# A change to a kernel

A Trainium2 kernel in raw Bass. Each change is traced through the code before it is run; then its result is given, and at the end why.

## The inputs

From the reference program:

~~~python
kernel_name = 'mk_gnn_resnorm_d2_gnn_r8_6b7390'
~~~

The reference program's inputs, by name, type and shape:

~~~text
x: float32 [1250, 512]
src: int32 [21250]
dst: int32 [21250]
edge_weight: float32 [21250]
node_vec1: float32 [1250, 1]
L0_gnn_f_w1: float32 [64, 16]
L0_gnn_f_b1: float32 [16]
L0_gnn_f_w2: float32 [16, 16]
L0_gnn_f_b2: float32 [16]
L0_gnn_s1_w: float32 [4, 16, 512]
L0_gnn_s1_b: float32 [4, 512]
L0_gnn_b1_w: float32 [4, 16, 512]
L0_gnn_b1_b: float32 [4, 512]
L0_gnn_wq: float32 [4, 512, 512]
L0_gnn_bq: float32 [4, 512]
L0_gnn_wk: float32 [4, 512, 512]
L0_gnn_bk: float32 [4, 512]
L0_gnn_wv: float32 [4, 512, 512]
L0_gnn_bv: float32 [4, 512]
L0_gnn_wo: float32 [4, 512, 512]
L0_gnn_bo: float32 [4, 512]
L0_gnn_s2_w: float32 [4, 16, 512]
L0_gnn_s2_b: float32 [4, 512]
L0_gnn_b2_w: float32 [4, 16, 512]
L0_gnn_b2_b: float32 [4, 512]
L0_gnn_m_w1: float32 [4, 512, 512]
L0_gnn_m_b1: float32 [4, 512]
L0_gnn_m_w2: float32 [4, 512, 512]
L0_gnn_m_b2: float32 [4, 512]
L1_gnn_weight: float32 [512, 512]
~~~

## The kernel

This version passes the check below. Parts that the changes do not touch are left out, as marked.

~~~python
from contextlib import ExitStack
import concourse.bass as bass
from concourse import mybir
ALU = mybir.AluOpType
ACT = mybir.ActivationFunctionType
AX = mybir.AxisListType
F32 = mybir.dt.float32
F32R = mybir.dt.float32r
BF16 = mybir.dt.bfloat16
F16 = mybir.dt.float16
I32 = mybir.dt.int32
P = 128
N = 1250
NT = -(-N // P)
NP = NT * P
LAST = N - (NT - 1) * P
D = 512
KT = D // P
H = 4
DH = D // H
LAYERS = 4
C16 = 16
FREQS = 32
EPS = 1e-5
SCALE = float(DH) ** -0.5
ABSENT = -1e30
E = 21250
GK = 3
GE = GK * P
NG = -(-E // GE)
# ... lines 31 to 34 left out
AHEAD = SBUFS - 1
UNROLL_G = 2 * CHUNK_G
ET = NG * GK
FULL_G = E // GE
TAIL_E = E - FULL_G * GE
GROUPS = NT // 2
# ... lines 41 to 46 stand in the diff
BIG = 3.0e38
COND_PART = (0, 0, 0, 1, 1, 2)
WEIGHT_PART = (0, 1, 2, 0, 1, 0)
START = NT
CW_TAIL = 2 * NT * N - (4 * NP + 2 * KT * NP + 4 * NP)
# ... lines 52 to 55 left out
WT_ROUNDS = ((0, 4), (4, 8), (8, NT))
# ... lines 57 to 65 left out
assert H * NT % LBUFS == 0
QKO = KT
MLP1 = QKO + 3 * H
MLP2 = MLP1 + KT
JOBS = ("v0", "v1", "qk0", "v2", "v3", "qk1", "v4", "v5", "qk2", "v6", "v7", "qk3", "v8", "qk4", "v9")
PER = dict(
    cond_ready=2 * NT, stats_ready=2 * NT, rstd_ready=2 * NT, y_ready=2 * NT, y_turned=2 * NT,
# ... lines 73 to 82 stand in the diff
    bias_cur=1,
)
def build(nc, T, out):
    ctx = ExitStack()
    with ctx:
        def sb(name, shape, dt, c=ctx):
            return c.enter_context(nc.sbuf_tensor(name, shape, dt))
        def sem(name):
            return ctx.enter_context(nc.semaphore(name))
        w_dram = nc.dram_tensor("w_table", [NT, P, N], F32).ap()
        l_dram = nc.dram_tensor("l_table", [NT, P, N], F32).ap()
        w_stack = nc.dram_tensor("w_stack", [SLOTS, C16, CKINDS, LAYERS, D], BF16).ap()
# ... lines 95 to 101 stand in the diff
        bn = sb("bn", [P, 2, 6], F32)
        mv = sb("mv", [P, 2 * NT, 2], F32)
        rs = sb("rs", [P, 2 * NT], F32)
        tiny = sb("tiny", [P, 1], F32)
# ... lines 106 to 112 stand in the diff
        fcol = sb("fcol", [64, 3], F32)
        fcol_i = sb("fcol_i", [64, 1], I32)
        oT_hi = sb("oT_hi", [P, PAIR], F32R)
        oT_lo = sb("oT_lo", [P, PAIR], F32R)
        with ExitStack() as prep:
            row_raw = sb("row_raw", [KINDS + CKINDS * C16, LAYERS * D], F32, prep)
            row_part = [sb(f"row_part{i}", [KINDS + CKINDS * C16, LAYERS * D], BF16, prep) for i in range(2)]
        with ExitStack() as fin:
            lw_hi = sb("lw_hi", [P, KT, D], F32R, fin)
            lw_lo = sb("lw_lo", [P, KT, D], F32R, fin)
        piece = sb("piece", [P, 2, D], F32)
        wqk_hi = sb("wqk_hi", [P, 2, KT, DH], F32R)
        wqk_lo = sb("wqk_lo", [P, 2, KT, DH], F32R)
        wo_hi = sb("wo_hi", [P, D], F32R)
        wo_lo = sb("wo_lo", [P, D], F32R)
        with ExitStack() as prep:
            with ExitStack() as late:
                cpart = [sb(f"cpart{i}", [C16, NP], BF16, late) for i in range(3)]
# ... lines 131 to 137 left out
        with ExitStack() as tables:
            CW = sb("CW", [P, 2, NT, N], F32, tables)
# ... lines 140 to 185 left out
        with ExitStack() as fin:
            z_hi = sb("z_hi", [P, NT, D], F32R, fin)
            z_lo = sb("z_lo", [P, NT, D], F32R, fin)
        v_hi = sb("v_hi", [P, NT, D], F32R)
        v_lo = sb("v_lo", [P, NT, D], F32R)
        with ExitStack() as start_of_layer:
            wv_hi = sb("wv_hi", [P, KT, D], F32R, start_of_layer)
            wv_lo = sb("wv_lo", [P, KT, D], F32R, start_of_layer)
        with ExitStack() as fin:
            lw_raw = sb("lw_raw", [P, KT, D], F32, fin)
# ... lines 196 to 200 left out
        with ExitStack() as start_of_layer:
            y1 = sb("y1", [P, 3, D], F32, start_of_layer)
        prob = sb("prob", [P, 3, NP], F32)
        ps = ctx.enter_context(nc.psum_tensor("ps", [P, 8 * 512], F32))
        def bank(b, lo=0, hi=512):
# ... lines 206 to 212 stand in the diff
        cond_raw, cond_hi, cond_parts, cstack_in, iota_set = (sem(n) for n in ("cond_raw", "cond_hi", "cond_parts", "cstack_in", "iota_set"))
        table_zero, edges_ready, edges_turned, eplan = (sem(n) for n in ("table_zero", "edges_ready", "edges_turned", "eplan"))
        flag_read = sem("flag_read")
        a_dist, a_onehot = sem("a_dist"), sem("a_onehot")
        e_win, e_parts, e_onehot, e_sum, e_added, e_chain = (sem(n) for n in ("e_win", "e_parts", "e_onehot", "e_sum", "e_added", "e_chain"))
        g_chain, g_onehot, g_sum, g_added = (sem(n) for n in ("g_chain", "g_onehot", "g_sum", "g_added"))
        tables_done, w_stored, mask_in, mask_ln, mask_done = (sem(n) for n in ("tables_done", "w_stored", "mask_in", "mask_ln", "mask_done"))
        x0_in = sem("x0_in")
        l_stored = sem("l_stored")
        l_in = [sem(f"l_in{i}") for i in range(LBUFS)]
        lw_in, lw_turned, lw_hi_done, lw_split = (sem(n) for n in ("lw_in", "lw_turned", "lw_hi_done", "lw_split"))
        fchain, fstats, frstd, x1_ready, x1_turned, x1_hi, x1_split = (sem(n) for n in ("fchain", "fstats", "frstd", "x1_ready", "x1_turned", "x1_hi", "x1_split"))
        fvar, x0_bn = sem("fvar"), sem("x0_bn")
        pool_passed, dve_passed, act_passed = sem("pool_passed"), sem("dve_passed"), sem("act_passed")
        z_ready, z_hi_done, z_split, pad_zero = (sem(n) for n in ("z_ready", "z_hi_done", "z_split", "pad_zero"))
        wt_in = [sem(f"wt_in{i}") for i in range(3)]
        wt_turned, wt_hi_done, wt_split, agg_ready, agg_added, res_ready = (sem(n) for n in ("wt_turned", "wt_hi_done", "wt_split", "agg_ready", "agg_added", "res_ready"))
        stored = [sem(f"stored{i}") for i in range(2)]
# ... lines 231 to 237 left out
        def nt(t):
            return slice(t * P, (t + 1) * P)
# ... lines 240 to 257 left out
        def piece_parts(n):
            raw = piece[:, n % 2, :]
            if n < QKO:
                return raw, wv_hi[:, n, :], wv_lo[:, n, :]
            if n >= MLP1:
                which, t = divmod(n - MLP1, KT)
                return raw, mw_hi[which][:, t, :], mw_lo[which][:, t, :]
            what = (n - QKO) % 3
            if what == 2:
                return raw, wo_hi[:], wo_lo[:]
            return raw.rearrange("p (t n) -> p t n", t=KT), wqk_hi[:, what], wqk_lo[:, what]
# ... lines 269 to 274 left out
        def _(sp):
            for s in counted:
                sp.sem_inc(s, START)
            sp.wait_ge(pre_set, 1)
            sp.dma_start(sin_a[:, 0:N], T["node_vec1"].rearrange("n o -> o n").broadcast_to([64, N])).then_inc(noise_in, 16)
            sp.dma_start(f_w1[:], T["L0_gnn_f_w1"]).then_inc(f_in, 16)
            sp.dma_start(f_b1[:, 0:1], T["L0_gnn_f_b1"].rearrange("(c o) -> c o", o=1)).then_inc(f_in, 16)
            sp.wait_ge(pre_set, 2)
            sp.dma_start(f_w2[0:C16, :], T["L0_gnn_f_w2"]).then_inc(f_in, 16)
            sp.dma_start(f_w2[32:33, :], T["L0_gnn_f_b2"].rearrange("(o c) -> o c", o=1)).then_inc(f_in, 16)
            sp.wait_ge(pre_set, 4)
            rows = FULL_G * GE
            for dst, src in ((src_i[:], T["src"]), (dst_i[:], T["dst"]), (ef[:, 3, :], T["edge_weight"])):
                sp.dma_start(dst[0:FULL_G, :], src[0:rows].rearrange("(g e) -> g e", e=GE)).then_inc(edge_in, 16)
                sp.dma_start(dst[FULL_G:NG, 0:TAIL_E], src[rows:E].rearrange("(o e) -> o e", o=1)).then_inc(edge_in, 16)
            sp.dma_start(dst_i[FULL_G:NG, TAIL_E:GE],
                         T["dst"][E - (GE - TAIL_E):E].rearrange("(o e) -> o e", o=1)).then_inc(edge_in, 16)
            for i, name in enumerate(("L0_gnn_bq", "L0_gnn_bk", "L0_gnn_m_b1")):
                rows = slice(i * LAYERS * KT, (i + 1) * LAYERS * KT)
                sp.dma_start(bias_rows[rows, :], T[name].rearrange("l (t p) -> (l t) p", p=P)).then_inc(bias_in, 16)
            for k, name in enumerate(("s1_b", "s2_b", "b1_b", "b2_b", "bv", "bo", "m_b2")):
                sp.dma_start(row_raw[k:k + 1, :], T["L0_gnn_" + name].rearrange("(o l) d -> o (l d)", o=1)).then_inc(rows_in, 16)
            for k, name in enumerate(("s1_w", "s2_w", "b1_w", "b2_w")):
                rows = slice(KINDS + k * C16, KINDS + (k + 1) * C16)
                sp.dma_start(row_raw[rows, :].rearrange("j (l d) -> j l d", l=LAYERS),
                             T["L0_gnn_" + name].rearrange("l j d -> j l d")).then_inc(rows_in, 16)
            sp.wait_ge(cond_parts, 1)
            for i, part in enumerate(COND_PART):
                sp.dma_start(cstack[i * C16:(i + 1) * C16, :], cpart[part][:]).then_inc(cstack_in, 16)
            sp.wait_ge(pre_set, 5)
            sp.wait_ge(cstack_in, 16 * SLOTS)
            sp.dma_start(x[:, 0:NT - 1, :], T["x"][0:(NT - 1) * P, :].rearrange("(t p) d -> p t d", p=P)).then_inc(x_in, 16)
            sp.dma_start(x[0:LAST, NT - 1, :], T["x"][(NT - 1) * P:N, :]).then_inc(x_in, 16)
            sp.wait_ge(row_parts, 3)
            for i, part in enumerate(WEIGHT_PART):
                for k in range(CKINDS):
                    sp.dma_start(w_stack[i, :, k].rearrange("j l d -> j (l d)"),
# ... lines 312 to 359 stand in the diff
            sp.dma_start(x0[:, 0:NT - 1, :], T["x"][0:(NT - 1) * P, :].rearrange("(t p) d -> p t d", p=P)).then_inc(x0_in, 16)
            sp.dma_start(x0[0:LAST, NT - 1, :], T["x"][(NT - 1) * P:N, :]).then_inc(x0_in, 16)
            sp.wait_ge(S["o_ready"], START + LAYERS * PER["o_ready"])
            sp.dma_start(lw_raw[:], T["L1_gnn_weight"].rearrange("(t p) d -> p t d", p=P)).then_inc(lw_in, 16)
            sp.wait_ge(pad_zero, 1)
            for j in range(NT):
                if j >= 3:
                    sp.wait_ge(wt_turned, 3 * (j - 2))
                sp.dma_start(prob[:, j % 3, 0:N], w_dram[j]).then_inc(wt_in[j % 3], 16)
# ... lines 369 to 375 left out
        def _(pool):
# ... lines 377 to 381 left out
            pool.wait_ge(iota_set, 3)
            pool.iota(iota_i[:], [[1, NP]], base=0, channel_multiplier=0).then_inc(iota_set, 1)
            pool.affine_select(out=ident[:], in_=ident[:], pattern=[[-1, P]], compare_op=ALU.not_equal,
# ... lines 385 to 391 stand in the diff
            for i in range(2):
                pool.wait_ge(row_parts, i + 1)
                pool.tensor_tensor(row_raw[:], row_raw[:], row_part[i][:], ALU.subtract).then_inc(rchain, 1)
# ... lines 395 to 400 left out
            with pool.If(flag < 1):
                with pool.Fori(0, NCH // 2) as i:
                    for c in range(2):
                        pool.wait_ge(e_win, i * 2 + c + 1)
                        pool.wait_ge(bias_in, 48)
                        for part in range(3):
                            oh = win[:, c, :, 0, :].rearrange("p (g b) w -> p g b w", b=GK)
                            o = win[:, c, :, 1 + part, :].rearrange("p (g b) w -> p g b w", b=GK)
                            wp = wpart[:, part, bass.ds(i * UNROLL_G + c * CHUNK_G, CHUNK_G), :]
                            m = pool.tensor_tensor(o, oh, wp.unsqueeze(3).to_broadcast([P, CHUNK_G, GK, WIN]), ALU.mult)
                        m.then_inc(e_parts, 1)
                pool.wait_ge(e_parts, NCH)
            for t in range(NT - 1):
                pool.wait_ge(S["stats_ready"], START + t + 1)
# ... lines 415 to 421 stand in the diff
                    pool.sem_inc(pool_passed, 1)
                def rsqrt(n):
                    i = n % (2 * NT)
                    wait("stats_ready", n + 1)
                    settled()
# ... lines 427 to 441 stand in the diff
                                       hT_hi[:, c % 2, 2 * half_:2 * half_ + 2, :].bitcast(F32), ALU.subtract)\
                        .then_inc(S["h_split"], 1)
# ... lines 444 to 473 stand in the diff
                rsqrt(2 * NT - 1)
                for c in range(GROUPS):
                    h_rest(c, 0)
                    h_rest(c, 1)
                    if c == 0:
# ... lines 479 to 487 stand in the diff
                i = n % 4
                pool.wait_ge(fstats, n + 1)
                pool.tensor_scalar(rs[:, i:i + 1], mv[:, i, 1:2], EPS, None, ALU.add).then_inc(fvar, 1)
# ... lines 491 to 493 left out
        def _(act):
# ... lines 495 to 498 left out
            act.activation(cpart32[:], ps[0:C16, 0:NP], ACT.Exp, bias=f_b1[:, 1:2], scale=-1.0).then_inc(hexp, 1)
            for i in range(3):
                act.wait_ge(rchain, i + 1)
                act.activation(row_part[i][:], row_raw[:], ACT.Copy).then_inc(row_parts, 1)
            act.wait_ge(cond_raw, 1)
            act.activation(cpart[0][:], ps[0:C16, 3 * 512:3 * 512 + NP], ACT.Copy).then_inc(cond_hi, 1)
            act.wait_ge(eplan, 2)
            flag = act.value_load(grow_i[0:1, NG:NG + 1], min_val=0, max_val=1)
            with act.If(flag < 1):
                def distance(group, j):
                    act.activation(dist[:, j % 2, :], iota_h[:], ACT.Abs, bias=eT[:, 0, GK - 1, group], scale=-1.0).then_inc(a_dist, 1)
                distance(slice(0, 1), 0)
                with act.Fori(0, NG // UNROLL_G) as i:
                    for j in range(UNROLL_G):
                        act.wait_ge(a_onehot, START + i * UNROLL_G + j)
                        act.sem_inc(act_passed, 1)
                        distance(bass.ds(i * UNROLL_G + j + 1, 1), j + 1)
                        act.wait_ge(a_dist, START + i * UNROLL_G + j + 1)
                        act.wait_ge(e_sum, START + i * UNROLL_G + j - AHEAD)
                        act.activation(onehot[:, j % SBUFS, GK - 1, :], dist[:, j % 2, :], ACT.Relu, bias=1.0, scale=-1.0)\
                           .then_inc(a_onehot, 1)
            for t in range(NT):
                if t == 0:
                    act.wait_ge(tables_done, 1)
                    act.wait_ge(flag_read, 1)
                    act.wait_ge(iota_set, 7)
# ... lines 525 to 533 stand in the diff
                    t = n % NT
                    wait("y_turned", n + 1)
                    act.activation(yT_hi[:, :, nt(t)], bank(5 + n % 2).rearrange("p (k c) -> p k c", k=KT),
                                   ACT.Copy).then_inc(S["y_hi"], 1)
                def qk_hi_(h, c):
                    wait("qk_ready", GROUPS * h + c + 1)
# ... lines 540 to 543 left out
                def v_hi_(t):
                    wait("v_ready", t + 1)
                    act.activation(v_hi[:, t, :], bank(job_bank(f"v{t}")), ACT.Copy).then_inc(S["v_hi"], 1)
                def exp(i):
                    wait("masked", i + 1)
                    buf = prob[:, i % 3, 0:N]
                    act.activation(buf, buf, ACT.Exp, bias=nmax[:, i % 4:i % 4 + 1], scale=-1.0,
                                   accum_out=rsum[:, i % 4:i % 4 + 1]).then_inc(S["exped"], 1)
                    wait("masked", i + 1)
                    act.dma_start(Lr[:, i % LBUFS, 0:N], l_dram[(i + LBUFS) % NT]).then_inc(l_in[i % LBUFS], 16)
                def pt_hi_(h, g, r):
                    n = (GROUPS * h + g) * 5 + r
                    wait("turned", n + 1)
                    if r == 0:
                        wait("o_ready", GROUPS * h + g)
                    o, i = round_view(PT_hi, n, r)
                    act.activation(o, i, ACT.Copy).then_inc(S["pt_hi"], 1)
                def o_hi_(h, g):
                    wait("o_ready", GROUPS * h + g + 1)
                    wait("wo_ready", NT * h + 2 * g)
                    act.activation(oT_hi[:], bank(7, 0, PAIR), ACT.Copy).then_inc(S["o_hi"], 1)
                def relu(c, half_):
# ... lines 566 to 570 left out
                        wait("m2_ready", 2 * (c - 1))
                    for i in range(2):
                        t = 2 * half_ + i
# ... lines 574 to 595 stand in the diff
                    if t == 1:
                        wait("bias_cur", 1)
                    if t:
# ... lines 599 to 605 left out
                for h in range(H):
                    for g in range(GROUPS):
                        last, more = g == GROUPS - 1, h < H - 1
# ... lines 609 to 612 left out
                        for r in range(5):
# ... lines 614 to 618 left out
                            for n in pieces(h, g, r):
                                piece_hi(n)
                    o_hi_(h, GROUPS - 1)
                    if h < H - 1:
# ... lines 623 to 626 left out
                for n in range(2):
                    piece_hi(MLP2 + n)
                for c in range(GROUPS):
# ... lines 630 to 632 left out
                    relu(c, 1)
                    if c < GROUPS - 1:
                        y_hi_(NT + 2 * c + 3)
# ... lines 636 to 641 stand in the diff
            for t in range(NT):
                act.wait_ge(x1_turned, t + 1)
                act.activation(yT_hi[:, :, nt(t)], bank(5 + t % 2).rearrange("p (k c) -> p k c", k=KT), ACT.Copy)\
                   .then_inc(x1_hi, 1)
                if t:
                    act.wait_ge(z_ready, t)
                    act.activation(z_hi[:, t - 1, :], bank(3 + (t - 1) % 2), ACT.Copy).then_inc(z_hi_done, 1)
            act.wait_ge(z_ready, NT)
            act.activation(z_hi[:, NT - 1, :], bank(3 + (NT - 1) % 2), ACT.Copy).then_inc(z_hi_done, 1)
            for j in range(NT):
                for r, (lo, hi) in enumerate(WT_ROUNDS):
# ... lines 653 to 656 left out
                    act.activation(WT_hi[:, j % 2, lo:hi, :], bank(5 + n % 2, 0, (hi - lo) * P).rearrange("p (k c) -> p k c", c=P),
                                   ACT.Copy).then_inc(wt_hi_done, 1)
        @block.vector
        def _(dve):
            dve.memset(sin_a[:, N:NP], 0.0).then_inc(pre_set, 1)
            dve.memset(f_w2[:], 0.0).then_inc(pre_set, 1)
            dve.memset(cstack[SLOTS * C16:STACK, :], 1.0).then_inc(dchain, 1)
# ... lines 664 to 694 left out
            dve.wait_ge(rows_in, 16 * (KINDS + CKINDS))
            dve.tensor_scalar(row_raw[0:2, :], row_raw[0:2, :], 1.0, None, ALU.add).then_inc(rchain, 1)
            dve.wait_ge(f_in, 16 * 4)
            dve.tensor_scalar(f_b1[:, 1:2], f_b1[:, 0:1], -1.0, None, ALU.mult).then_inc(hsilu, 1)
# ... lines 699 to 702 left out
            cols = GK * NG
# ... lines 704 to 723 left out
            dve.tensor_tensor(hcond[0:C16, :], sin_b[0:C16, :], cpart32[:], ALU.mult).then_inc(hsilu, 1)
# ... lines 725 to 749 left out
            with dve.If(flag < 1):
                with dve.Fori(0, NG // UNROLL_G) as i:
                    for j in range(UNROLL_G):
# ... lines 753 to 760 left out
                        ahead = bass.ds(i * UNROLL_G + j + AHEAD, 1)
# ... lines 762 to 771 left out
                dve.wait_ge(e_chain, START + 3 * NG)
            with dve.Else():
                with dve.Fori(0, NT) as s:
                    with dve.Fori(0, NG) as g:
                        for b in range(GK):
                            step = s * NG * GK + g * GK + b
                            dve.wait_ge(g_chain, START + 3 * step)
# ... lines 779 to 782 left out
                            dve.wait_ge(g_chain, START + 3 * step + 1)
# ... lines 784 to 788 left out
                            for k in range(2):
                                dst = CW[:, k, bass.ds(s, 1), :].rearrange("p o n -> p (o n)")
                                dve.tensor_tensor(dst, dst, ps[:, k * 1536:k * 1536 + N], ALU.add).then_inc(g_chain, 1)
                dve.wait_ge(g_chain, START + 3 * NT * ET)
            dve.memset(viol[:], 0.0).then_inc(tables_done, 1)
            def absences(t):
                if t >= 2:
                    dve.wait_ge(mask_done, t - 1)
                dve.tensor_scalar(absent[:, t % 2, :], CW[:, 0, t, :], 0.0, ABSENT, ALU.is_equal, ALU.mult).then_inc(mask_in, 1)
            dve.wait_ge(x_in, 32)
            absences(0)
            for t in range(NT):
# ... lines 801 to 806 left out
                dve.scalar_tensor_tensor(out=CW[:, 0, t, :], in0=lnt[:, t % 2, :], scalar=1.0 / SCALE,
                                         in1=absent[:, t % 2, :], op0=ALU.mult, op1=ALU.add).then_inc(mask_done, 1)
                if t < NT - 1:
                    dve.wait_ge(S["bn_done"], START + t + 1)
                    dve.bn_aggr(mv[:, t, :], bn[:, t % 2, :]).then_inc(S["stats_ready"], 1)
            dve.wait_ge(mask_done, NT)
            with dve.Fori(0, LAYERS) as l:
                def wait(name, n):
                    dve.wait_ge(S[name], START + l * PER[name] + n)
                def settled():
                    dve.sem_inc(dve_passed, 1)
                def stats(n):
                    if n < NT:
                        wait("x_mlp", n - NT + 1)
                    elif n < 2 * NT:
                        wait("x_added", (H - 1) * NT + n % NT + 1)
# ... lines 823 to 832 left out
                def center(n):
# ... lines 834 to 839 left out
                    dve.scalar_tensor_tensor(out=y, in0=x[:, n % NT, :], scalar=mv[:, n, 0:1], in1=bank(b),
                                             op0=ALU.subtract, op1=ALU.mult).then_inc(S["centered"], 1)
                def norm(n):
                    y, b = rows_of(n)
                    wait("centered", n + 1)
                    wait("rstd_ready", n + 1)
                    dve.scalar_tensor_tensor(out=y, in0=y, scalar=rs[:, n:n + 1], in1=bank(b + 1),
                                             op0=ALU.mult, op1=ALU.add).then_inc(S["y_ready"], 1)
                def y_lo_(n):
                    wait("y_hi", n + 1)
                    dve.tensor_tensor(yT_lo[:, :, nt(n % NT)], bank(5 + n % 2).rearrange("p (k c) -> p k c", k=KT),
                                      yT_hi[:, :, nt(n % NT)].bitcast(F32), ALU.subtract).then_inc(S["y_split"], 1)
                def qk_lo_(h, c):
                    wait("qk_hi", GROUPS * h + c + 1)
                    b = qk_bank(h, c)
                    for i, (hi, lo) in enumerate(((q_hi, q_lo), (k_hi, k_lo))):
                        m = dve.scalar_tensor_tensor(out=lo[:, pair(c)], in0=bank(b, i * PAIR, (i + 1) * PAIR),
                                                     scalar=bias[:, i, h:h + 1], in1=hi[:, pair(c)].bitcast(F32),
                                                     op0=ALU.add, op1=ALU.subtract)
                    m.then_inc(S["qk_split"], 1)
                def v_lo_(t):
                    wait("v_hi", t + 1)
                    dve.tensor_tensor(v_lo[:, t, :], bank(job_bank(f"v{t}")), v_hi[:, t, :].bitcast(F32),
                                      ALU.subtract).then_inc(S["v_split"], 1)
                def mask(i):
                    wait("scores_ready", i + 1)
                    if i >= 3:
                        g, j = divmod(i - 3, 2)
                        wait("turned", 5 * g + (5 if j else 3))
                    dve.wait_ge(l_in[i % LBUFS], l * (16 * H * NT // LBUFS) + 16 * (i // LBUFS + 1))
                    settled()
                    off = (i % 2) * N
                    dve.tensor_tensor_reduce(prob[:, i % 3, 0:N], ps[:, off:off + N], Lr[:, i % LBUFS, 0:N], -SCALE, BIG,
                                             ALU.add, ALU.min, nmax[:, i % 4:i % 4 + 1]).then_inc(S["masked"], 1)
                def recip(i):
                    r = slice(i % 4, i % 4 + 1)
# ... lines 876 to 882 stand in the diff
                    wait("pt_hi", n + 1)
                    hi, i = round_view(PT_hi, n, r)
                    lo, _ = round_view(PT_lo, n, r)
                    dve.tensor_tensor(lo, i, hi.bitcast(F32), ALU.subtract).then_inc(S["pt_split"], 1)
                def o_lo_(h, g):
                    wait("o_hi", GROUPS * h + g + 1)
                    dve.tensor_tensor(oT_lo[:], bank(7, 0, PAIR), oT_hi[:].bitcast(F32), ALU.subtract).then_inc(S["o_split"], 1)
                def add_wo(h, t):
                    i = NT * h + t
# ... lines 892 to 898 stand in the diff
                for t in range(2):
                    center(t)
                    norm(t)
                for t in range(NT):
# ... lines 903 to 911 left out
                    if t + 2 < NT:
                        norm(t + 2)
# ... lines 914 to 921 left out
                for h in range(H):
                    for g in range(GROUPS):
                        last, more = g == GROUPS - 1, h < H - 1
# ... lines 925 to 996 left out
            def z_lo_(t):
                dve.wait_ge(z_hi_done, t + 1)
                dve.tensor_tensor(z_lo[:, t, :], bank(3 + t % 2), z_hi[:, t, :].bitcast(F32), ALU.subtract).then_inc(z_split, 1)
            dve.wait_ge(S["x_mlp"], START + LAYERS * NT)
            dve.wait_ge(x0_in, 32)
            residual(0)
            for t in range(KT):
                dve.wait_ge(lw_hi_done, t + 1)
                dve.tensor_tensor(lw_lo[:, t, :], bank(5 + t % 2), lw_hi[:, t, :].bitcast(F32), ALU.subtract).then_inc(lw_split, 1)
# ... lines 1006 to 1048 left out
        def _(pe):
            def mm(o, a, b, start, stop):
                return pe.matmul(o, a, b, start=start, stop=stop)
            def mm3(o, a_hi, a_lo, b_hi, b_lo, start, stop):
                mm(o, a_hi, b_hi, start, False)
                mm(o, a_hi, b_lo, False, False)
                return mm(o, a_lo, b_hi, False, stop)
# ... lines 1056 to 1062 left out
            cols = GK * NG
# ... lines 1064 to 1095 left out
            with pe.Else():
                with pe.Fori(0, NT) as s:
                    with pe.Fori(0, NG) as g:
                        for b in range(GK):
                            step = s * NG * GK + g * GK + b
                            pe.wait_ge(g_onehot, step + 1)
                            pe.wait_ge(g_chain, START + 3 * step)
# ... lines 1103 to 1108 left out
            pe.wait_ge(cstack_in, 16 * SLOTS)
            pe.wait_ge(tables_done, 1)
            with pe.Fori(0, LAYERS) as l:
                m_last = [("v_split", NT)]
                def wait(name, n):
                    pe.wait_ge(S[name], START + l * PER[name] + n)
# ... lines 1115 to 1117 left out
                def cond(n):
# ... lines 1119 to 1126 left out
                    elif n == NT:
                        wait("masked", H * NT)
# ... lines 1129 to 1133 left out
                def turn_y(n):
# ... lines 1135 to 1139 left out
                    if n in (NT, NT + 1):
                        wait("pt_split", PER["pt_split"] - 1 + n - NT)
# ... lines 1142 to 1157 left out
                def qk(h, c):
# ... lines 1159 to 1161 left out
                    elif c < 3:
                        wait("masked", NT * h)
                    else:
                        wait("qk_split", GROUPS * h + c - 2)
                    if c == 0:
                        wait("piece_split", QKO + 3 * h + 2)
# ... lines 1168 to 1172 left out
                    m.then_inc(S["qk_ready"], 1)
                def values(t):
                    wait("y_split", t + 1)
                    job_bank_free(f"v{t}")
                    if t == 0:
                        wait("piece_split", QKO)
                    o = bank(job_bank(f"v{t}"))
                    mm(o, cstack[:, nt(t)], stacks[:, BV, :], True, False)
                    for k in range(KT):
                        m = mm3(o, yT_hi[:, k, nt(t)], yT_lo[:, k, nt(t)], wv_hi[:, k, :], wv_lo[:, k, :], False, k == KT - 1)
                    m.then_inc(S["v_ready"], 1)
                def scores(i, chunks):
                    for b in chunks:
                        if b in (0, 2, 3):
                            wait("masked", i if b == 2 else max(i - 1, 0))
                        lo, hi = max(b * 512, (i % 2) * N), min((b + 1) * 512, (i % 2 + 1) * N)
                        off = (i % 2) * N
                        m = mm3(ps[:, lo:hi], q_hi[:, nt(i % NT)], q_lo[:, nt(i % NT)], k_hi[:, lo - off:hi - off],
                                k_lo[:, lo - off:hi - off], True, True)
                    return m
                def scores_a(h, t, part):
                    i = NT * h + t
                    if part == 0:
                        scores(i, (0, 1) if t % 2 == 0 else (3, 4))
                    else:
                        scores(i, (2,)).then_inc(S["scores_ready"], 1)
# ... lines 1199 to 1205 stand in the diff
                        wait("pt_split", n - 1)
                    for at, (j, d) in enumerate(ROUNDS[r]):
                        m = pe.transpose(bank(5 + n % 2, at * P, (at + 1) * P), prob[:, (NT * h + 2 * g + j) % 3, d * P:(d + 1) * P],
                                         ident[:])
                    m.then_inc(S["turned"], 1)
                def out_heads(h, g):
                    take_m("o_split", GROUPS * h + g + 1)
                    order = (8, 9, 0, 1, 2, 3, 4, 5, 6, 7)
                    for d in order:
                        if d in (8, 0, 4):
                            wait("pt_split", (GROUPS * h + g) * 5 + {8: 3, 0: 4, 4: 5}[d])
                        m = mm3(bank(7, 0, PAIR), v_hi[:, d, h * DH:(h + 1) * DH], v_lo[:, d, h * DH:(h + 1) * DH], PT_hi[:, d, :], PT_lo[:, d, :],
                                d == order[0], d == order[-1])
                    m.then_inc(S["o_ready"], 1)
                def project(h, g, j):
                    t = 2 * g + j
                    take_m("x_added", NT * h + t + 1)
                    if j == 0:
                        wait("o_split", GROUPS * h + g + 1)
# ... lines 1225 to 1233 stand in the diff
                        wait("h_relu", n - 1)
                    if half_ == 0:
                        wait("y_split", NT + 2 * c + 2)
                    if n == 0:
                        wait("piece_split", MLP2)
                    for i in range(2):
                        t = 2 * half_ + i
                        for k in range(KT):
                            m = mm3(bank(2 + half_, i * PAIR, (i + 1) * PAIR), mw_hi[0][:, k, nt(t)], mw_lo[0][:, k, nt(t)],
                                    yT_hi[:, k, pair(c)], yT_lo[:, k, pair(c)], k == 0, k == KT - 1)
                    m.then_inc(S["h_ready"], 1)
                def mlp_out(t):
                    c, j = divmod(t, 2)
                    if j:
                        take_m("x_mlp", t + 1)
                    elif t:
                        wait("x_mlp", t - 1)
                    if j == 0:
                        wait("h_split", 2 * c + 2)
# ... lines 1253 to 1259 stand in the diff
                    m.then_inc(S["m2_ready"], 1)
                pe.wait_ge(stacks1_in, l * 16 * 2 + 16 * 2)
                cond(0)
# ... lines 1263 to 1271 left out
                pe.wait_ge(stacks2_in, l * 16 * 3 + 16 * 3)
# ... lines 1273 to 1277 left out
                for h in range(H):
                    for g in range(GROUPS):
                        last, more = g == GROUPS - 1, h < H - 1
# ... lines 1281 to 1324 left out
            pe.wait_ge(S["y_split"], START + LAYERS * PER["y_split"])
# ... lines 1326 to 1351 left out
            def turn_w(j, r):
                n = 3 * j + r
                lo, hi = WT_ROUNDS[r]
# ... lines 1355 to 1381 left out
def kernel(**inputs):
# ... lines 1383 to 1388 left out
    T = {name: nc.dram_tensor(f"in_{name}_dram", a.shape, _mybir.dt.from_np(a.dtype), kind="ExternalInput").ap()
# ... lines 1390 to 1394 left out
~~~

## The check

Each version is built for the chip and then run in the instruction-level simulator with its race detector on. The run must end, and the outputs must be finite and agree with the reference within bounds. A version can fail by a data race, a semaphore race, a deadlock, NaN or inf, wrong values, a read of memory that it has not written, or a refusal by the build. The simulator fills memory that was never written with NaN and refuses most reads of bytes that still belong to an earlier tile. The race detector takes semaphore waits and drains, with what follows from them, as order. Queue order serves between TensorE's matmuls and transposes, except in the row-tile case below; on another engine it does not order a compute instruction's write after an earlier compute instruction's read, whatever the distance. It also counts as data races, when nothing orders them, two engines on one PSUM bank and 32-partition quadrant, reads included; two matmuls from different row tiles of one tiling mode into one bank and quadrant; and two Pool instructions in which different Q7 cores both read or both write the same 16 partitions, the cores being counted from each operand's start partition. A wait on an engine's compute instruction covers its earlier compute instructions. Most reads of SBUF or PSUM bytes last written under another tensor's name are refused, padding included.

## Change 1, to the kernel above

~~~diff
--- before.py
+++ after.py
@@ -41,6 +41,8 @@
 PAIR = 2 * P
 SLOTS = 6
 STACK = SLOTS * C16 + 3
+MB2_AT = 5
+AHEAD_PIECES = KT + 2
 S1, S2, B1, B2, BV, BO, MB2 = range(7)
 KINDS, CKINDS = 7, 4
 BIAS_ROWS = 3 * LAYERS * KT
@@ -73,10 +75,10 @@
     y_hi=2 * NT, y_split=2 * NT,
     qk_ready=H * GROUPS, qk_hi=H * GROUPS, qk_split=H * GROUPS,
     v_ready=NT, v_hi=NT, v_split=NT,
-    scores_ready=H * NT, masked=H * NT, exped=H * NT, recip_ready=H * NT, probs_ready=H * NT,
+    scores_ready=H * NT, masked=H * NT, exped=H * NT, recip_ready=H * NT,
     turned=H * GROUPS * 5, pt_hi=H * GROUPS * 5, pt_split=H * GROUPS * 5,
     o_ready=H * GROUPS, o_hi=H * GROUPS, o_split=H * GROUPS,
-    wo_ready=H * NT, x_added=H * NT,
+    wo_ready=H * NT, x_added=H * NT, bo_added=NT,
     bn_done=2 * NT, centered=2 * NT, inverted=H * NT, var_eps=2 * NT, h_ready=2 * GROUPS, h_relu=2 * GROUPS, h_split=2 * GROUPS,
     m2_ready=NT, x_mlp=NT,
     piece_hi=4 * H + 2 * KT, piece_split=4 * H + 2 * KT, pads_zero=3,
@@ -95,7 +97,8 @@
         b_stack = nc.dram_tensor("b_stack", [3, KINDS, LAYERS, D], BF16).ap()
         ident = sb("ident", [P, P], F32)
         cstack = sb("cstack", [STACK, NP], BF16)
-        stacks = sb("stacks_sb", [STACK, KINDS, D], BF16)
+        stacks = sb("stacks_sb", [STACK, KINDS - 1, D], BF16)
+        bo_rows = sb("bo_rows", [P, D], F32)
         bias_all = sb("bias_all", [P, 3, LAYERS, KT], F32)
         bias = sb("bias", [P, 3, KT], F32)
         half = sb("half", [P, 1], F32)
@@ -106,7 +109,7 @@
         nmax = sb("nmax", [P, 4], F32)
         rsum = sb("rsum", [P, 4], F32)
         rinv = sb("rinv", [P, 4], F32)
-        rnorm = sb("rnorm", [P, 4], F32)
+        rnorm = sb("rnorm", [P, 8], F32)
         f_w1 = sb("f_w1", [64, C16], F32)
         f_w2 = sb("f_w2", [33, C16], F32)
         f_b1 = sb("f_b1", [C16, 2], F32)
@@ -206,7 +209,7 @@
             return ps[:, b * 512 + lo:b * 512 + hi]
         S = {name: sem(name) for name in PER}
         piece_in = [sem(f"piece_in{i}") for i in range(2)]
-        stacks1_in, stacks2_in = sem("stacks1_in"), sem("stacks2_in")
+        stacks1_in, stacks2_in, bo_in = sem("stacks1_in"), sem("stacks2_in"), sem("bo_in")
         noise_in, f_in, bias_in, x_in, edge_in = (sem(n) for n in ("noise_in", "f_in", "bias_in", "x_in", "edge_in"))
         pre_set, rows_in, row_parts, stack_out, stack_zero = (sem(n) for n in ("pre_set", "rows_in", "row_parts", "stack_out", "stack_zero"))
         rchain, dchain, sin_ready, emb_ready, hraw, hexp, hsilu = (sem(n) for n in ("rchain", "dchain", "sin_ready", "emb_ready", "hraw", "hexp", "hsilu"))
@@ -312,48 +315,62 @@
                                  row_part[part][KINDS + k * C16:KINDS + (k + 1) * C16, :]).then_inc(stack_out, 16)
             for part in range(3):
                 sp.dma_start(b_stack[part].rearrange("k l d -> k (l d)"), row_part[part][0:KINDS, :]).then_inc(stack_out, 16)
+            def load_stacks(l, w, b, loaded):
+                sp.dma_start(stacks[0:SLOTS * C16, w, :],
+                             w_stack[:, :, w, bass.ds(l, 1), :].rearrange("i j k o d -> (i j) k (o d)")).then_inc(loaded, 16)
+                sp.dma_start(stacks[SLOTS * C16:STACK, b, :],
+                             b_stack[:, b, bass.ds(l, 1), :].rearrange("i k o d -> i k (o d)")).then_inc(loaded, 16)
+            def start_rows(l):
+                load_stacks(l, slice(S1, CKINDS, 2), slice(S1, BV + 1, 2), stacks1_in)
+                sp.dma_start(bo_rows[:], T["L0_gnn_bo"][bass.ds(l, 1), :].broadcast_to([P, D])).then_inc(bo_in, 16)
+            def load_piece(l, n):
+                sp.wait_ge(S["piece_split"], START + l * PER["piece_split"] + n - 1)
+                dst = piece[:, n % 2, :]
+                if QKO <= n < MLP1:
+                    h, what = divmod(n - QKO, 3)
+                    if what < 2:
+                        w = T[("L0_gnn_wq", "L0_gnn_wk")[what]]
+                        src = w[bass.ds(l, 1), :, h * DH:(h + 1) * DH].rearrange("o (t p) n -> p (o t) n", p=P)
+                        dst = dst.rearrange("p (t n) -> p t n", t=KT)
+                    else:
+                        src = T["L0_gnn_wo"][bass.ds(l, 1), h * DH:(h + 1) * DH, :].rearrange("o p n -> p (o n)")
+                else:
+                    name, t = ("L0_gnn_wv", n) if n < QKO else (("L0_gnn_m_w1", n - MLP1) if n < MLP2 else ("L0_gnn_m_w2", n - MLP2))
+                    src = T[name][bass.ds(l, 1), t * P:(t + 1) * P, :].rearrange("o p n -> p (o n)")
+                sp.dma_start(dst, src).then_inc(piece_in[n % 2], 16)
+            sp.wait_ge(stack_zero, 1)
+            sp.wait_ge(stack_out, 16 * (SLOTS * CKINDS + 3))
+            start_rows(0)
+            for n in range(2):
+                load_piece(0, n)
             sp.wait_ge(tables_done, 1)
             sp.dma_start(w_dram.rearrange("t p n -> p t n"), CW[:, 1]).then_inc(w_stored, 16)
             sp.wait_ge(w_stored, 16)
-            sp.wait_ge(stack_zero, 1)
-            sp.wait_ge(stack_out, 16 * (SLOTS * CKINDS + 3))
             for t in range(NT):
                 sp.wait_ge(mask_done, t + 1)
                 sp.dma_start(l_dram[t], CW[:, 0, t, :]).then_inc(l_stored, 16)
+            for n in range(2, AHEAD_PIECES):
+                load_piece(0, n)
             sp.wait_ge(l_stored, 16 * NT)
             for i in range(LBUFS):
                 sp.dma_start(Lr[:, i, 0:N], l_dram[i]).then_inc(l_in[i], 16)
-            with sp.Fori(0, LAYERS) as l:
-                def load_stacks(w, b, loaded):
-                    sp.dma_start(stacks[0:SLOTS * C16, w, :],
-                                 w_stack[:, :, w, bass.ds(l, 1), :].rearrange("i j k o d -> (i j) k (o d)")).then_inc(loaded, 16)
-                    sp.dma_start(stacks[SLOTS * C16:STACK, b, :],
-                                 b_stack[:, b, bass.ds(l, 1), :].rearrange("i k o d -> i k (o d)")).then_inc(loaded, 16)
-                def load_piece(n):
-                    sp.wait_ge(S["piece_split"], START + l * PER["piece_split"] + max(n - 1, 0))
-                    dst = piece[:, n % 2, :]
-                    if QKO <= n < MLP1:
-                        h, what = divmod(n - QKO, 3)
-                        if what < 2:
-                            w = T[("L0_gnn_wq", "L0_gnn_wk")[what]]
-                            src = w[bass.ds(l, 1), :, h * DH:(h + 1) * DH].rearrange("o (t p) n -> p (o t) n", p=P)
-                            dst = dst.rearrange("p (t n) -> p t n", t=KT)
-                        else:
-                            src = T["L0_gnn_wo"][bass.ds(l, 1), h * DH:(h + 1) * DH, :].rearrange("o p n -> p (o n)")
-                    else:
-                        name, t = ("L0_gnn_wv", n) if n < QKO else (("L0_gnn_m_w1", n - MLP1) if n < MLP2 else ("L0_gnn_m_w2", n - MLP2))
-                        src = T[name][bass.ds(l, 1), t * P:(t + 1) * P, :].rearrange("o p n -> p (o n)")
-                    sp.dma_start(dst, src).then_inc(piece_in[n % 2], 16)
-                sp.wait_ge(S["v_ready"], START + l * PER["v_ready"])
-                load_stacks(slice(S1, CKINDS, 2), slice(S1, BV + 1, 2), stacks1_in)
-                for n in range(QKO + 2):
-                    load_piece(n)
+            def layer(l, more):
                 sp.wait_ge(S["m2_ready"], START + l * NT)
-                load_stacks(slice(S2, CKINDS, 2), slice(S2, BO + 1, 2), stacks2_in)
-                sp.dma_start(stacks[SLOTS * C16:STACK, MB2:KINDS, :],
+                load_stacks(l, slice(S2, CKINDS, 2), slice(S2, CKINDS, 2), stacks2_in)
+                sp.dma_start(stacks[SLOTS * C16:STACK, MB2_AT:MB2_AT + 1, :],
                              b_stack[:, MB2:KINDS, bass.ds(l, 1), :].rearrange("i k o d -> i k (o d)")).then_inc(stacks2_in, 16)
-                for n in range(QKO + 2, PER["piece_split"]):
-                    load_piece(n)
+                if more:
+                    sp.wait_ge(S["v_ready"], START + l * PER["v_ready"] + NT)
+                    sp.wait_ge(S["bo_added"], START + l * PER["bo_added"] + NT)
+                    start_rows(l + 1)
+                for n in range(AHEAD_PIECES, PER["piece_split"]):
+                    load_piece(l, n)
+                if more:
+                    for n in range(AHEAD_PIECES):
+                        load_piece(l + 1, n)
+            with sp.Fori(0, LAYERS - 1) as l:
+                layer(l, True)
+            layer(LAYERS - 1, False)
             sp.wait_ge(S["masked"], START + LAYERS * PER["masked"])
             for i in range(LBUFS):
                 sp.wait_ge(l_in[i], 16 * (LAYERS * H * NT // LBUFS + 1))
@@ -385,7 +402,7 @@
                                fill=1.0, base=0, channel_multiplier=1).then_inc(iota_set, 1)
             pool.memset(half[:], -0.5).then_inc(iota_set, 1)
             pool.memset(tiny[:], 2.0 ** -60).then_inc(iota_set, 1)
-            pool.memset(stacks[0:SLOTS * C16, CKINDS:KINDS, :], 0.0).then_inc(stack_zero, 1)
+            pool.memset(stacks[0:SLOTS * C16, CKINDS:KINDS - 1, :], 0.0).then_inc(stack_zero, 1)
             pool.wait_ge(stack_zero, 1)
             pool.memset(CW[:, 0], 0.0).then_inc(table_zero, 1)
             pool.wait_ge(table_zero, 1)
@@ -415,7 +432,7 @@
                 pool.tensor_scalar(rs[:, t:t + 1], mv[:, t, 1:2], EPS, None, ALU.add).then_inc(S["var_eps"], 1)
                 pool.wait_ge(S["var_eps"], START + t + 1)
                 pool.tensor_tensor(rs[:, t:t + 1], rs[:, t:t + 1], half[:], ALU.pow).then_inc(S["rstd_ready"], 1)
-            with pool.Fori(0, LAYERS) as l:
+            def layer(l, more):
                 def wait(name, n):
                     pool.wait_ge(S[name], START + l * PER[name] + n)
                 def settled():
@@ -427,15 +444,13 @@
                     pool.tensor_scalar(rs[:, i:i + 1], mv[:, i, 1:2], EPS, None, ALU.add).then_inc(S["var_eps"], 1)
                     wait("var_eps", n + 1)
                     pool.tensor_tensor(rs[:, i:i + 1], rs[:, i:i + 1], half[:], ALU.pow).then_inc(S["rstd_ready"], 1)
-                def rest(n):
-                    wait("piece_hi", n + 1)
+                def rest(n, after=0):
+                    wait("piece_hi", after * PER["piece_hi"] + n + 1)
                     raw, hi, lo = piece_parts(n)
                     pool.tensor_tensor(lo, raw, hi.bitcast(F32), ALU.subtract).then_inc(S["piece_split"], 1)
-                def norm(i):
-                    wait("recip_ready", i + 1)
-                    settled()
-                    buf, r = prob[:, i % 3, 0:N], rnorm[:, i % 4:i % 4 + 1]
-                    pool.tensor_scalar(buf, buf, r, 1.0, ALU.mult, ALU.mult).then_inc(S["probs_ready"], 1)
+                def add_bo(t):
+                    wait("centered", t + 1)
+                    pool.tensor_tensor(x[:, t, :], x[:, t, :], bo_rows[:], ALU.add).then_inc(S["bo_added"], 1)
                 def h_rest(c, half_):
                     wait("h_relu", 2 * c + half_ + 1)
                     pool.tensor_tensor(hT_lo[:, c % 2, 2 * half_:2 * half_ + 2, :], h32[:, half_],
@@ -444,30 +459,22 @@
                 wait("h_relu", 0)
                 settled()
                 pool.tensor_copy(bias[:], bias_all[:, :, bass.ds(l, 1), :].rearrange("p k o t -> p k (o t)")).then_inc(S["bias_cur"], 1)
-                for n in range(QKO + 2):
-                    rest(n)
                 rsqrt(NT - 1)
                 wait("y_turned", NT)
                 settled()
                 for b in range(3):
                     pool.memset(prob[:, b, N:NP], 0.0).then_inc(S["pads_zero"], 1)
-                norm(0)
-                norm(1)
+                pool.wait_ge(bo_in, l * 16 + 16)
+                for t in range(NT):
+                    add_bo(t)
                 for h in range(H):
                     for g in range(GROUPS):
-                        if g < GROUPS - 1:
-                            norm(NT * h + 2 * g + 2)
                         for r in range(5):
                             for n in pieces(h, g, r):
                                 rest(n)
                         if h == H - 1 and g:
                             rsqrt(NT + 2 * g - 2)
                             rsqrt(NT + 2 * g - 1)
-                        if g < GROUPS - 1:
-                            norm(NT * h + 2 * g + 3)
-                    if h < H - 1:
-                        norm(NT * (h + 1))
-                        norm(NT * (h + 1) + 1)
                 for n in range(2):
                     rest(MLP2 + n)
                 rsqrt(2 * NT - 2)
@@ -479,9 +486,19 @@
                         for n in range(2, KT):
                             rest(MLP2 + n)
                     if c:
+                        if more and c < GROUPS - 1:
+                            rest(2 * c - 2, 1)
+                            rest(2 * c - 1, 1)
                         for t in (2 * c - 2, 2 * c - 1):
                             rsqrt(2 * NT + t)
                 rsqrt(3 * NT - 2)
+            for n in range(AHEAD_PIECES):
+                pool.wait_ge(S["piece_hi"], START + n + 1)
+                raw, hi, lo = piece_parts(n)
+                pool.tensor_tensor(lo, raw, hi.bitcast(F32), ALU.subtract).then_inc(S["piece_split"], 1)
+            with pool.Fori(0, LAYERS - 1) as l:
+                layer(l, True)
+            layer(LAYERS - 1, False)
             pool.wait_ge(S["m2_ready"], START + LAYERS * NT)
             pool.memset(prob[:, :, N:NP], 0.0).then_inc(pad_zero, 1)
             for n in range(2 * NT):
@@ -525,9 +542,13 @@
                 if t >= 2:
                     act.wait_ge(mask_done, t - 1)
                 act.activation(lnt[:, t % 2, :], CW[:, 0, t, :], ACT.Ln, bias=tiny[:]).then_inc(mask_ln, 1)
+            for n in range(AHEAD_PIECES):
+                act.wait_ge(piece_in[n % 2], 16 * (n // 2 + 1))
+                raw, hi, _ = piece_parts(n)
+                act.activation(hi, raw, ACT.Copy).then_inc(S["piece_hi"], 1)
             act.wait_ge(w_stored, 16)
             act.wait_ge(l_stored, 16 * NT)
-            with act.Fori(0, LAYERS) as l:
+            def layer(l, more):
                 def wait(name, n):
                     act.wait_ge(S[name], START + l * PER[name] + n)
                 def y_hi_(n):
@@ -574,22 +595,18 @@
                         for o in (h32[:, half_, i, :], hT_hi[:, c % 2, t, :]):
                             m = act.activation(o, bank(2 + half_, i * PAIR, (i + 1) * PAIR), ACT.Relu, bias=bias[:, 2, t:t + 1])
                     m.then_inc(S["h_relu"], 1)
-                def piece_hi(n):
-                    if n < QKO:
-                        wait("o_ready", 0)
-                    elif n >= MLP2:
+                def piece_hi(n, after=0):
+                    if n < QKO or n >= MLP2:
                         wait("o_ready", H * GROUPS)
                     elif n >= MLP1:
                         wait("masked", H * NT)
                     elif (n - QKO) % 3 < 2:
-                        wait("qk_ready", GROUPS * ((n - QKO) // 3))
+                        wait("qk_ready", GROUPS * ((n - QKO) // 3 + after * H))
                     else:
                         wait("wo_ready", NT * ((n - QKO) // 3))
-                    act.wait_ge(piece_in[n % 2], l * 8 * PER["piece_split"] + 16 * (n // 2 + 1))
+                    act.wait_ge(piece_in[n % 2], (l + after) * 8 * PER["piece_split"] + 16 * (n // 2 + 1))
                     raw, hi, _ = piece_parts(n)
                     act.activation(hi, raw, ACT.Copy).then_inc(S["piece_hi"], 1)
-                for n in range(QKO + 2):
-                    piece_hi(n)
                 wait("m2_ready", 0)
                 for t in range(NT):
                     y_hi_(t)
@@ -636,6 +653,12 @@
                     if c == 0:
                         for n in range(2, KT):
                             piece_hi(MLP2 + n)
+                    elif more and c < GROUPS - 1:
+                        piece_hi(2 * c - 2, 1)
+                        piece_hi(2 * c - 1, 1)
+            with act.Fori(0, LAYERS - 1) as l:
+                layer(l, True)
+            layer(LAYERS - 1, False)
             for t in range(KT):
                 act.wait_ge(lw_turned, t + 1)
                 act.activation(lw_hi[:, t, :], bank(5 + t % 2), ACT.Copy).then_inc(lw_hi_done, 1)
@@ -876,7 +899,7 @@
                     wait("exped", i + 1)
                     dve.reciprocal(rinv[:, r], rsum[:, r]).then_inc(S["inverted"], 1)
                     wait("inverted", i + 1)
-                    dve.scalar_tensor_tensor(out=rnorm[:, r], in0=nmax[:, r], scalar=-ABSENT * SCALE * 0.1, in1=rinv[:, r],
+                    dve.scalar_tensor_tensor(out=rnorm[:, i % 8:i % 8 + 1], in0=nmax[:, r], scalar=-ABSENT * SCALE * 0.1, in1=rinv[:, r],
                                              op0=ALU.is_lt, op1=ALU.mult).then_inc(S["recip_ready"], 1)
                 def pt_lo_(h, g, r):
                     n = (GROUPS * h + g) * 5 + r
@@ -892,7 +915,11 @@
                     wait("wo_ready", i + 1)
                     if h:
                         wait("x_added", i - NT + 1)
-                    dve.tensor_tensor(x[:, t, :], bank(7), x[:, t, :], ALU.add).then_inc(S["x_added"], 1)
+                    else:
+                        wait("bo_added", t + 1)
+                    wait("recip_ready", i + 1)
+                    dve.scalar_tensor_tensor(out=x[:, t, :], in0=bank(7), scalar=rnorm[:, i % 8:i % 8 + 1], in1=x[:, t, :],
+                                             op0=ALU.mult, op1=ALU.add).then_inc(S["x_added"], 1)
                 def add_mlp(t):
                     wait("m2_ready", t + 1)
                     dve.tensor_tensor(x[:, t, :], bank(4 + 3 * (t % 2)), x[:, t, :], ALU.add).then_inc(S["x_mlp"], 1)
@@ -1199,7 +1226,7 @@
                 def turn(h, g, r):
                     n = (GROUPS * h + g) * 5 + r
                     if r in (0, 2):
-                        wait("probs_ready", NT * h + 2 * g + (1 if r == 0 else 2))
+                        wait("exped", NT * h + 2 * g + (1 if r == 0 else 2))
                     if n < 2:
                         wait("y_split", NT - 1 + n)
                     else:
@@ -1225,9 +1252,7 @@
                     if g == 0 and j == 0:
                         wait("piece_split", QKO + 3 * h + 3)
                     cols = slice(j * P, (j + 1) * P)
-                    if h == 0:
-                        mm(bank(7), cstack[:, nt(t)], stacks[:, BO, :], True, False)
-                    mm3(bank(7), oT_hi[:, cols], oT_lo[:, cols], wo_hi[:], wo_lo[:], h > 0, True).then_inc(S["wo_ready"], 1)
+                    mm3(bank(7), oT_hi[:, cols], oT_lo[:, cols], wo_hi[:], wo_lo[:], True, True).then_inc(S["wo_ready"], 1)
                 def hidden(c, half_):
                     n = 2 * c + half_
                     if c:
@@ -1253,7 +1278,7 @@
                     if t == 0:
                         wait("piece_split", MLP2 + KT)
                     o = bank(4 + 3 * j)
-                    mm(o, cstack[:, nt(t)], stacks[:, MB2, :], True, False)
+                    mm(o, cstack[:, nt(t)], stacks[:, MB2_AT, :], True, False)
                     for k in range(KT):
                         m = mm3(o, hT_hi[:, c % 2, k, nt(j)], hT_lo[:, c % 2, k, nt(j)], mw_hi[1][:, k, :], mw_lo[1][:, k, :],
                                 False, k == KT - 1)
~~~

### Trace

1. Hunks in order.
- Constants: MB2_AT=5, AHEAD_PIECES=KT+2=6.
- PER: `probs_ready` goes, `bo_added=NT` comes.
- Buffers: `stacks` loses one kind (-1024 B per partition), `bo_rows` [P, D] F32 arrives (+2048 B), `rnorm` goes from 4 to 8 columns (+16 B).
- Semaphore `bo_in`.
- SP: pieces 0..5 and the first rows of layer 0 load before the loop; layer l loads the head of layer l+1; the last layer is peeled.
- Pool: memset of kinds 4:6; `norm` removed, `add_bo` added; prologue `rest` for 6 pieces; `rest(n, 1)` in the MLP phase.
- ACT: the same prologue and look-ahead for `piece_hi`.
- DVE: `recip` writes `rnorm[i % 8]`; `add_wo` scales by it.
- PE: `turn` waits on `exped`; `project` drops the BO matmul; `mlp_out` reads kind 5.

2. Does the algebra hold? `prob` stays unnormalised, and bank(7) holds rows of tile t by D. Row scaling commutes with the V and Wo products, so `rnorm` per partition in `add_wo` gives the same sum. `bo` leaves the scaled bank and enters x once, through `add_bo`. With `start=True` for every h, bank 7 starts fresh. Values agree. The new `scalar_tensor_tensor` has one PSUM input and two SBUF operands starting at partition 0, which is legal.

3. Stack indices. b slices: `slice(S1, BV+1, 2)` is 0,2,4; `slice(S2, CKINDS, 2)` is 1,3; MB2 goes to 5. Weight rows of 4 and 5 are zeroed by `CKINDS:KINDS - 1`. stacks2_in still gets 3 DMAs (48) and stacks1_in gets 2 (32). All match PE's waits.

4. Can start_rows(l+1) overwrite live rows? It waits v_ready START+10(l+1), and kinds 0, 2 and 4 are read by PE no later than in its last `values`. `bo_rows` waits bo_added START+10(l+1), the last Pool reader. The bo_in value 16 at l=0 and 32 at l=1 match `l * 16 + 16`. Closed.

5. Piece counts. There are 24 pieces per layer and 12 per buffer, hence 192 = 8*24. Prologue n=0..5 uses piece_in 16,16,32,32,48,48. load_piece(0,0) waits START-1, n=1 waits START, n=2 waits START+1 (piece 0 split). For l+1, n=0 waits START+24(l+1)-1, so piece 22 is consumed. The look-ahead on ACT and Pool handles 0,1 at c=1, 2,3 at c=2, 4,5 at c=3. The last layer adds none. Counts agree.

6. Deadlock? SP holds pieces 6.. until v_ready NT and bo_added NT. The start needs pieces 0..5 only (`values` waits QKO, qk(0,0) waits 6). add_bo needs centered, y_turned and bo_in, all ahead of heads. Piece 23 needs split 22, which Pool gives at c=0, before ACT waits for next-layer piece 0 at c=1. In the prologue ACT finishes its Ln loop before its pieces, and SP's first two loads precede it. No cycle.

7. Do early DMAs into `piece` hit `row_raw`? Row tables take 8192+4096+4096 B; piece, wqk and wo take 4096+4096+4096+2048+2048 B at the same base. SP waits row_parts 3 and the whole stack_out first, so raw readers and DMA readers of the parts have ended. Closed.

8. Early writes of wv_hi[0..1] by ACT come after Ln(9), which waits mask_done 8, so mask t=9 may still run. Pieces 2..5 come after mask_done 10. Does `wv` share bytes with `lnt` or `absent`? If q/k, yT and another 4*NP, the terms of CW_TAIL, lie before v, then v covers words 20480..30720 from CW's start. CW ends at 25000, and two 2500-word tables would end at 30000, below wv. Those allocations are left out, so this is only consistent, not proven.

9. Look-ahead writes into wv during MLP. ACT waits o_ready H*GROUPS of this layer, the same event the old `wait("o_ready", 0)` named a layer later. What else overlays wv, `lw_raw` apart, is left out. The old code did not wait for the last m2_ready there, so MLP2 weights are unlikely to share it. wqk pieces 4,5 wait qk_ready 5*(0+4)=20, all readers done.

10. x ordering. add_bo(t) waits centered t+1, a DVE instruction that covers the earlier statistics read of that tile. add_wo at h=0 waits bo_added t+1. Both cross-engine edges are present.

11. rnorm reuse. recip(i+8) overwrites what add_wo(i) reads, on DVE. Queue order does not count, but `wait("inverted", i + 1)` sits before the write and covers earlier DVE instructions. Removed `norm` calls show recips running only a few tiles ahead of the group, so add_wo(i) comes before recip(i+8). 40 % 8 = 0 keeps layers consistent. The read waits recip_ready i+1.

12. Does removing probs_ready leave nmax unordered? mask(i) waits scores_ready i+1, whose chunk 2 waits masked i, so mask(i-1) and all before it on DVE are finished, recip(i-4) among them. exp(i) rewriting rsum waits masked i+1. Closed.

13. Pads. `pool.memset(prob[:, b, N:NP], 0.0)` follows y_turned NT, and PE's transposes with d=9 read columns 1250..1279. Formerly probs_ready, a later Pool increment, covered the memsets. Now `turn` waits exped, y_split or pt_split. The printed chain exped → masked → scores_ready reaches Pool only at rsqrt(NT-1), before the memsets. Is there another edge? `pads_zero=3` is counted per layer in PER, unlike pool_passed, which is the form a `wait("pads_zero", ...)` needs; no printed line contains it. PE's call sites of `turn` and parts of ACT's head loop are left out. The printed lines leave this edge open, neither shown nor refuted.

14. Space: net growth is 1040 B per partition; the total cannot be formed.

15. Weighing: counts, deadlock, algebra, x, bo_rows and rnorm all close. The riskiest access is PE's transpose of the prob pads after `exped` replaces `probs_ready`; it closes only through a pads_zero wait in the omitted code, which the per-layer count suggests. If that is missing, the failure would be a data race, with step 8's overlay a lesser candidate of the same kind. The forecast leans to a pass.

Verdict before the run: it passes the check (chance of passing: 62 in 100).

### Result

The version deadlocked.

~~~text
DeadlockException: Deadlock detected!
simulate(): machine quiescent with 7 timeline(s) still parked — deadlock:
  Core 0: ACT waits for PL, PL waits for ACT.
  The program has branches, so an instruction said to be still to come may never run.
  Core 0: ACT is stuck at I-2476 (EventSemaphore, just before kernel.py:596): h_split (Sem132) is 14 and must be >= 15. PL I-848 (TensorTensor, kernel.py:456) adds 1 on each pass of its loop, and PL is stuck in that loop at I-872; 19 more instructions would add to it.
  Core 0: PL is stuck at I-872 (TensorTensor, kernel.py:450): piece_hi (Sem135) is 34 and must be >= 35. ACT I-1590 (Activation, kernel.py:609) adds 1 on each pass of its loop, and ACT is stuck in that loop at I-2476; 35 more instructions would add to it.
  Core 0: PE is stuck at I-9733 (EventSemaphore, just before kernel.py:1173): y_ready (Sem103) is 29 and must be >= 30. DVE I-4158 (TensorScalarPtr, kernel.py:869) adds 1 on each pass of its loop, and DVE is stuck in that loop at I-5602; 19 more instructions would add to it.
  Core 0: DVE is stuck at I-5602 (TensorTensor, kernel.py:873): y_hi (Sem105) is 28 and must be >= 29. ACT I-1458 (Activation, kernel.py:557) adds 1 on each pass of its loop, and ACT is stuck in that loop at I-2476; 39 more instructions would add to it.
  Core 0: SP is stuck at I-10607 (FusedRegOps, just before kernel.py:340): piece_split (Sem136) is 34 and must be >= 35. PL I-714 (TensorTensor, kernel.py:450) adds 1 on each pass of its loop, and PL is stuck in that loop at I-872; 41 more instructions would add to it.
~~~

## Trying a fix

PL waits in `rest(0, 1)` for `piece_hi` 35 = 10 + 24 + 1; it has 34, every piece of layer 0 and no look-ahead. ACT has given `y_hi` 28 = 10 + 18, so `y_hi_(NT + 2 * c + 3)` at c = 2 is behind it, and c = 1 skipped `piece_hi(0, 1)`. The reason is printed: ACT's head loop assigns `last, more = g == GROUPS - 1, h < H - 1`, which replaces the argument of the change's `layer(l, more)` and leaves it False. PL therefore never reaches `h_rest(2, 0)`, which would raise `h_split` to ACT's 15; the stops of PE, DVE and SP likely follow. The layer flag needs its own name on ACT. Pool's and SP's printed loops do not assign `more`, so they stay; renaming the head loop's name would touch left-out uses.

~~~diff
--- before.py
+++ after.py
@@ -549,5 +549,5 @@
             act.wait_ge(w_stored, 16)
             act.wait_ge(l_stored, 16 * NT)
-            def layer(l, more):
+            def layer(l, ahead):
                 def wait(name, n):
                     act.wait_ge(S[name], START + l * PER[name] + n)
@@ -654,5 +654,5 @@
                         for n in range(2, KT):
                             piece_hi(MLP2 + n)
-                    elif more and c < GROUPS - 1:
+                    elif ahead and c < GROUPS - 1:
                         piece_hi(2 * c - 2, 1)
                         piece_hi(2 * c - 1, 1)
~~~

ACT now issues pieces 0 to 5 of the next layer at c = 1, 2, 3, in the order in which Pool's `rest` takes them; SP can load piece 0 once `piece_split` is 33. The last layer passes False and issues none. What remains is what the deadlock may have hidden: the early writes to `wv_hi` and `wv_lo` over left-out tensors, and the pads of `prob` without `probs_ready`. A pass is more likely than not. Chance of passing: 74 in 100.

The patched version passed the check.

The run confirms that the flag's name was the fault: with `ahead`, ACT issues its look-ahead and the count closes. It was not run on a chip. The patch cures the fault with no wait beyond those that the change wrote, and gives up nothing of the change. Renaming the head loop's `more` would also do, but touches left-out lines. Placing `y_hi_` at c = 2 rested partly on left-out lines. The pass reports no race on the pads or the `wv` writes.

## Why change 1 failed

The rule is Python's scoping: a parameter is a local name of its function, and a later assignment in the same body replaces it for all that follows. The flag is read when the program is built, so a lost True means instructions that are never emitted. Before the change the body stood directly in `with act.Fori(0, LAYERS) as l:` and took no flag, so the head loop's `more` replaced nothing.

A chip would hang as well: ACT and Pool wait on each other in the emitted program, and the Trainium skill's page on debugging hangs names unsatisfiable semaphore waits as a cause.

The trace in hindsight. Step 5 went wrong: "The look-ahead on ACT and Pool handles 0,1 at c=1". It took `more` at the `elif` to be still the argument of `layer(l, True)`. The kernel prints the head loop's assignment, and the diff prints the parameter of the same name around it; the two had to be read together. Pool's new head loop appears whole in the diff without that assignment, so the two engines disagree.

Step 6, "No cycle", rested on the same assumption: it has ACT waiting for the next layer's piece 0 at c=1, a wait that is never emitted. Its "Piece 23 needs split 22" is also loose. The wait asks for 22 splits, the last being that of piece 21, which Pool gives before its loop over c and not at c=0.

Step 13 left the pad edge open. The patched version leaves that code unchanged and passed, so it was no fault under this check. Step 15 ranked that access as the main risk and leaned to a pass; its claim that counts and deadlock close fails with steps 5 and 6.

To carry over. When a loop body becomes a function with a new flag parameter, search the whole body on each engine for an assignment to that name before counting any increments that the flag guards.
